# A change to a kernel

A Trainium2 kernel in raw Bass. Each change is traced through the code before it is run; then its result is given, and at the end why.

## The inputs

From the reference program:

~~~python
kernel_name = 'mk_flamingo_gated_d1_seqx_r8_4f330a'
~~~

The reference program's inputs, by name, type and shape:

~~~text
x: float32 [4, 256, 256]
ctx_1024: float32 [4, 64, 128]
mask_BxS2_bf1: bool [4, 64]
g_xattn: float32 [1]
g_ffn: float32 [1]
L0_xattn_Wq: float32 [256, 2048]
L0_xattn_Wk: float32 [128, 1024]
L0_xattn_Wv: float32 [128, 1024]
L0_xattn_Wo: float32 [2048, 256]
L0_ffn_gate_w: float32 [4, 256]
L0_ffn_w1: float32 [4, 512, 256]
L0_ffn_w3: float32 [4, 512, 256]
L0_ffn_w2: float32 [4, 256, 512]
L0_ffn_sw1: float32 [256, 256]
L0_ffn_sw3: float32 [256, 256]
L0_ffn_sw2: float32 [256, 256]
~~~

## The kernel

This version passes the check below. Parts that the changes do not touch are left out, as marked.

~~~python
import math
from contextlib import ExitStack
import concourse.bass as bass
from concourse import mybir
F32 = mybir.dt.float32
F32R = mybir.dt.float32r
BF16 = mybir.dt.bfloat16
I32 = mybir.dt.int32
U32 = mybir.dt.uint32
U8 = mybir.dt.uint8
ALU = mybir.AluOpType
ACT = mybir.ActivationFunctionType
AX = mybir.AxisListType
P = 128
NB, T, D = 4, 256, 256
S, DV = 64, 128
NH, NG, HD = 16, 8, 128
KD = D // P
NT = NB * T // P
TPB = T // P
NE, H, HS = 4, 512, 256
JE, JS = H // P, HS // P
NM = JS + NE * JE
SW = NH * S
KVQ = 2 * HD + 2 * D
UPC = 2 * KD * P
FFC = UPC + D
REG = 4 * SW * KD
NBLK = 2 * NT + NE - 1
NJ = NT
NCOL = NE * NJ + NE - 1
RS = 4
SCALE = float(HD) ** -0.5
# ... lines 34 to 40 stand in the diff
    eng.wait_ge(sem, n)
def build(nc, x, ctxT_kv0, mask, gates, kvq, wo, gwT, ffn, ident_c, before_c, out):
    with ExitStack() as ctx:
        def sb(name, shape, dt=F32):
            return ctx.enter_context(nc.sbuf_tensor(name, shape, dt))
        def sem(name):
            return ctx.enter_context(nc.semaphore(name))
        reg = sb("reg", [P, NB, REG], F32R)
        reg_at = nc.sbuf_base - NB * REG * 4
        def over(name, b, at, shape, dt):
            return nc.alloc_sbuf_tensor_at(name, shape, dt, offset=reg_at + (b * REG + at) * 4)
# ... lines 52 to 62 left out
        ident = sb("ident", [P, P])
        before = sb("before", [P, NE * NE])
# ... lines 65 to 84 left out
        mhalf = sb("mhalf", [P, NT])
        euler = sb("euler", [P, NT * NE])
# ... lines 87 to 91 left out
        lsub = sb("lsub", [P, NT, NE])
        lexp = sb("lexp", [P, NT, NE])
        lsum = sb("lsum", [P, NT])
        lrcp = sb("lrcp", [P, NT])
# ... lines 96 to 98 left out
        keep16 = sb("keep16", [P, NT, NE], BF16)
        keep = sb("keep", [P, NT, NE])
        rest = sb("rest", [P, NT, NE])
        comb = sb("comb", [P, NT * NE])
        cres = sb("cres", [P, NT * NE])
        place = sb("place", [P, NT * NE], I32)
        slot = sb("slot", [P, NT * NE], I32)
        blk = sb("blk", [P, NT * NE], I32)
        hit = sb("hit", [P, NT * NE, NJ], BF16)
        val = sb("val", [P, NT * NE, 5], BF16)
        iota_j = sb("iota_j", [P, P])
        iota_i = sb("iota_i", [P, NBLK])
        earlier = sb("earlier", [P, P], BF16)
        ones16 = sb("ones16", [P, P], BF16)
        ones4 = sb("ones4", [P, NE])
        from_end = sb("from_end", [P, NT])
# ... lines 115 to 121 stand in the diff
        col = sb("col", [P, NBLK], I32)
# ... lines 123 to 128 stand in the diff
        VO_hi = reg[:, :, 4 * SW:6 * SW].rearrange("p b (g n) -> p b g n", g=NG)
        VO_lo = reg[:, :, 6 * SW:8 * SW].rearrange("p b (g n) -> p b g n", g=NG)
        WE = JE * FFC
        e_hi = reg[:, :, 0:WE]
        e_lo = reg[:, :, WE:2 * WE]
        SP = 2 * WE
        spot = over("spot", 0, SP, [P, NT * NE, P], BF16)
        s_hid = over("s_hid", 1, SP, [P, 2, HS], F32)
        s_y = over("s_y", 1, SP + 512, [P, 2, D], F32)
        sT_hi = over("sT_hi", 1, SP + 1024, [P, 2, HS], F32R)
        sT_lo = over("sT_lo", 1, SP + 1536, [P, 2, HS], F32R)
        hT = over("hT", 2, SP, [P, 2, 2, H], F32R)
        hT_hi, hT_lo = hT[:, :, 0, :], hT[:, :, 1, :]
        sel = over("sel", 2, SP + 1024, [P, NT * NE, 5, NJ], BF16)
        gT_hi = over("gT_hi", 3, SP, [P, 2, KD * P], F32R)
        gT_lo = over("gT_lo", 3, SP + 512, [P, 2, KD * P], F32R)
        hid_f = over("hid_f", 3, SP + 1024, [P, 2, H], F32)
        x_blk = probs[:, 0, :].rearrange("p (s n) -> p s n", s=4)
        y_blk = probs[:, 1, :].rearrange("p (s n) -> p s n", s=4)
        raw_kvq = raw
        raw_wo = probs[:, 0, :].rearrange("p (s n) -> p s n", s=2)
        VT = probs[:, 1, 0:2 * NB * S].rearrange("p (s n) -> p s n", s=2)
# ... lines 151 to 156 left out
        x2d = nc.dram_tensor("x2d", (NT * P, D), F32, kind="Internal").ap()
        bankP, bankQ, bankR, bankS = [ctx.enter_context(nc.psum_tensor(f"bank{c}", [P, 2, 512], F32)) for c in "PQRS"]
        scores_ps = [bankP, bankQ]
        up_ps = [bankP, bankQ]
        su_ps = [bankP[:, 0, :], bankP[:, 1, :]]
# ... lines 162 to 172 stand in the diff
        ffn_ld = [sem(f"ffn_ld{i}") for i in range(RS)]
        prep = sem("prep")
        onerow_ok, tg_ok, made_ok = sem("onerow_ok"), sem("tg_ok"), sem("made_ok")
        gwhi_ok, gwlo_ok = sem("gwhi_ok"), sem("gwlo_ok")
        kv_ps, k_hi, kv_sb = sem("kv_ps"), sem("k_hi"), sem("kv_sb")
        wq_hi, wq_lo = sem("wq_hi"), sem("wq_lo")
# ... lines 179 to 184 left out
        sc_ps, mx_ok, sub_ok, exp_ok = sem("sc_ps"), sem("mx_ok"), sem("sub_ok"), sem("exp_ok")
        den_ok, rcp_ok, p_ok = sem("den_ok"), sem("rcp_ok"), sem("p_ok")
        pt_ps, pt_hi, pt_lo = sem("pt_ps"), sem("pt_hi"), sem("pt_lo")
        pv_ps, x1_ok, st2, mv2_ok = sem("pv_ps"), sem("x1_ok"), sem("st2"), sem("mv2_ok")
        vare2_ok, rstd2_ok, mrneg2_ok, xn2_ok = sem("vare2_ok"), sem("rstd2_ok"), sem("mrneg2_ok"), sem("xn2_ok")
        x2_ps, x2_hi, x2_lo = sem("x2_ps"), sem("x2_hi"), sem("x2_lo")
        x2_st = [sem(f"x2_st{i}") for i in range(2)]
# ... lines 192 to 199 stand in the diff
        xf_ok, base_st = sem("xf_ok"), sem("base_st")
        gx_ld = [sem(f"gx_ld{i}") for i in range(4)]
        g_ps, g_hi, g_lo = sem("g_ps"), sem("g_hi"), sem("g_lo")
        u_ps, h_silu, h_gate, h_ps, h_hi, h_lo, y_ps, y_ok, y_add = [sem(n) for n in (
            "u_ps", "h_silu", "h_gate", "h_ps", "h_hi", "h_lo", "y_ps", "y_ok", "y_add")]
# ... lines 205 to 269 left out
        def _(pe):
# ... lines 271 to 316 left out
            def scores_half(n, hf):
# ... lines 318 to 321 left out
                for k in range(KD):
                    mm = split3(pe, acc, xT_hi[:, k, cols(n)], xT_lo[:, k, cols(n)],
# ... lines 324 to 331 left out
            def turn_p(n, q):
                if q == 0:
                    pe.wait_ge(p_ok, n + 1)
                for g in range(NG // 2):
                    c = (q * NG // 2 + g) * P
                    mm = pe.transpose(bankR[:, q, g * P:(g + 1) * P], probs[:, n % 2, c:c + P], ident[:, :])
# ... lines 338 to 345 stand in the diff
                    mm = split3(pe, pv_acc[n], PT_hi[:, g, :], PT_lo[:, g, :], VO_hi[:, n // TPB, g, :], VO_lo[:, n // TPB, g, :],
                                g == 0, g == NG - 1)
                if q == 1:
                    mm.then_inc(pv_ps, 1)
            def attend_and_turn(n):
                for q in range(2):
                    attend(n, q)
                    if n + 1 < NT:
                        turn_p(n + 1, q)
                    if q == 0 and n >= 2:
                        gate_logits(n - 2)
# ... lines 357 to 362 left out
            def gate_logits(n):
                pe.wait_ge(x2_lo, n + 1)
                for k in range(KD):
                    for i, half in enumerate((xT_hi, xT_lo)):
                        mm = pe.matmul(turn_ps[:, 0:2 * NE], half[:, k, cols(n)], gw[:, k, :], start=k + i == 0, stop=k + i == KD)
                mm.then_inc(lg_ps, 1)
            def shared_up(n):
                pe.wait_ge(x2_lo, n + 1)
                wait(pe, s_gate, n - 1)
                mats = "p s (m k n) -> p k m s n"
                for k in range(KD):
                    mm = split3(pe, su_ps[n % 2], xT_hi[:, k, cols(n)], xT_lo[:, k, cols(n)],
                                w_hi[:, :, 0:UPC].rearrange(mats, m=2, k=KD)[:, k], w_lo[:, :, 0:UPC].rearrange(mats, m=2, k=KD)[:, k],
                                k == 0, k == KD - 1)
                mm.then_inc(s_up, 1)
            def shared_turn(n):
                pe.wait_ge(s_gate, n + 1)
                wait(pe, s_lo, n)
                for j in range(JS):
                    mm = pe.transpose(sh_ps[:, j * P:(j + 1) * P], s_hid[:, n % 2, j * P:(j + 1) * P], ident[:, :])
                mm.then_inc(s_ps, 1)
            def shared_down(n):
                pe.wait_ge(s_lo, n + 1)
                wait(pe, s_out, n)
                for j in range(JS):
                    o = slice(j * P, (j + 1) * P)
                    mm = split3(pe, sd_ps, sT_hi[:, n % 2, o], sT_lo[:, n % 2, o], w_hi[:, j, UPC:FFC], w_lo[:, j, UPC:FFC],
                                j == 0, j == JS - 1)
                mm.then_inc(s_dn, 1)
            def places(h):
                t0, t1 = GROUPS[h]
# ... lines 394 to 417 stand in the diff
                    pe.wait_ge(lg_rd, NT)
                wait(pe, g_lo, i)
                for k in range(KD):
# ... lines 421 to 428 stand in the diff
                wait(pe, h_gate, i - 1)
                hi = e_hi[:, bass.ds(e, 1), :].rearrange("p a (j c) -> p (a j) c", c=FFC)
                lo = e_lo[:, bass.ds(e, 1), :].rearrange("p a (j c) -> p (a j) c", c=FFC)
                for mat in range(2):
                    for k in range(KD):
                        o = (mat * KD + k) * P
                        mm = split3(pe, up_ps[i % 2][:, mat, :], gT_hi[:, i % 2, k * P:(k + 1) * P], gT_lo[:, i % 2, k * P:(k + 1) * P],
                                    hi[:, :, o:o + P], lo[:, :, o:o + P], k == 0, k == KD - 1)
# ... lines 437 to 445 stand in the diff
                wait(pe, y_ok, i)
                hi = e_hi[:, bass.ds(e, 1), :].rearrange("p a (j c) -> p (a j) c", c=FFC)
                lo = e_lo[:, bass.ds(e, 1), :].rearrange("p a (j c) -> p (a j) c", c=FFC)
                for j in range(JE):
                    o = slice(j * P, (j + 1) * P)
                    mm = split3(pe, y_acc, hT_hi[:, i % 2, o], hT_lo[:, i % 2, o], hi[:, j, UPC:FFC], lo[:, j, UPC:FFC],
# ... lines 452 to 488 left out
            for n in range(2, 5):
                scores(n + 3)
                attend_and_turn(n)
                turn_x2(n - 1)
            attend_and_turn(5)
# ... lines 494 to 554 stand in the diff
        @block.scalar
        def _(act):
            def split_wq(g, s, n):
                act.wait_ge(kvq_ld[s], (n + 1) * 16)
                wait(act, a_ps, (g - 1) * 2)
                act.copy(w_hi[:, s, 0:2 * D], raw_kvq[:, s, 2 * HD:KVQ]).then_inc(wq_hi, 1)
# ... lines 561 to 608 left out
            def split_w(m):
                s = (m + 2) % RS
                act.wait_ge(ffn_ld[s], (m // RS + 1) * 16)
                if m < JS:
                    act.wait_ge(a_ps, 2 * NG)
                    to = w_hi[:, m, :]
                else:
                    e, j = divmod(m - JS, JE)
                    act.wait_ge(sc_ps, (e + 1) * TPB)
                    to = e_hi[:, e, j * FFC:(j + 1) * FFC]
                act.copy(to, raw[:, s, :]).then_inc(wf_hi, 1)
# ... lines 620 to 627 left out
            def shared_out(n):
                act.wait_ge(s_dn, n + 1)
                wait(act, xf_ok, n - 1)
                act.activation(s_y[:, n % 2, :], sd_ps, ACT.Copy, scale=tg[:, 1:2]).then_inc(s_out, 1)
            def split_block(i):
                act.wait_ge(g_ps, i + 1)
                wait(act, u_ps, 2 * (i - 1))
                act.copy(gT_hi[:, i % 2, :], turn_ps[:, 0:D]).then_inc(g_hi, 1)
            def silu_block(i):
                act.wait_ge(u_ps, 2 * i + 1)
                wait(act, h_ps, i - 1)
                act.activation(hid_f[:, i % 2, :], up_ps[i % 2][:, 0, :], ACT.Silu).then_inc(h_silu, 1)
# ... lines 640 to 656 stand in the diff
            act.wait_ge(const_ld, 80)
            act.activation(tg[:, :], gates_sb[:, :], ACT.Tanh).then_inc(tg_ok, 1)
            act.copy(gw[:, :, 0:NE], gw_sb[:, :].rearrange("p (k e) -> p k e", k=KD)).then_inc(gwhi_ok, 1)
# ... lines 660 to 694 left out
            for n in range(2, 6):
# ... lines 696 to 698 left out
                split_w(2 * n)
                normal_x2(n - 1)
                split_w(2 * n + 1)
# ... lines 702 to 745 stand in the diff
        @block.vector
        def _(dve):
            def split_kv(g, s):
                dve.wait_ge(k_hi, g + 1)
                dve.tensor_tensor(KT_lo[:, s, :], bankP[:, s, 0:NB * S], KT_hi[:, s, :].bitcast(F32), ALU.subtract)
# ... lines 751 to 800 left out
            def reciprocal(n):
                dve.wait_ge(den_ok, n + 1)
                wait(dve, p_ok, n - 1)
                dve.reciprocal(rcp[:, n % 2, :], den[:, n % 2, :]).then_inc(rcp_ok, 1)
# ... lines 805 to 818 left out
            def add_attention(n):
                dve.wait_ge(pv_ps, n + 1)
                b = n // TPB
                dve.scalar_tensor_tensor(xtile(n), pv_acc[n], tga[:, b:b + 1], xtile(n), ALU.mult, ALU.add).then_inc(x1_ok, 1)
# ... lines 823 to 832 left out
            def read_logits(n):
                dve.wait_ge(lg_ps, n + 1)
                dve.tensor_reduce(logits[:, n, :], turn_ps[:, 0:2 * NE].rearrange("p (i e) -> p e i", i=2), AX.X, ALU.add).then_inc(lg_rd, 1)
            def shared_gate(n):
                dve.wait_ge(s_silu, n + 1)
                dve.tensor_tensor(s_hid[:, n % 2, :], su_ps[n % 2][:, HS:2 * HS], s_hid[:, n % 2, :], ALU.mult).then_inc(s_gate, 1)
            def shared_split(n):
                dve.wait_ge(s_hi, n + 1)
# ... lines 841 to 847 stand in the diff
                dve.wait_ge(lg_rd, t1)
                dve.wait_ge(made_ok, 2)
                dve.tensor_reduce(lmax[:, t0:t1], lg, AX.X, ALU.max).then_inc(route, 1)
                dve.tensor_tensor(pairs(gt), lg.unsqueeze(2).to_broadcast([P, nt, NE, NE]),
                                  lg.unsqueeze(3).to_broadcast([P, nt, NE, NE]), ALU.is_gt).then_inc(route, 1)
# ... lines 853 to 860 left out
                dve.wait_ge(route, k + 4)
                dve.tensor_tensor(gt[:, t0:t1, :], gt[:, t0:t1, :], eq[:, t0:t1, :], ALU.add).then_inc(route, 1)
                dve.wait_ge(route, k + 5)
                dve.tensor_reduce(rank[:, t0:t1, :], pairs(gt), AX.X, ALU.add).then_inc(route, 1)
                dve.wait_ge(route, k + 6)
# ... lines 866 to 953 stand in the diff
                dve.tensor_copy(tok[:, i:i + 1], tok_tab[:, bass.ds(c, 1)]).then_inc(tok_ok, 1)
            def split_block(i):
                dve.wait_ge(g_hi, i + 1)
                dve.tensor_tensor(gT_lo[:, i % 2, :], turn_ps[:, 0:D], gT_hi[:, i % 2, :].bitcast(F32), ALU.subtract).then_inc(g_lo, 1)
            def gate_block(i):
                dve.wait_ge(h_silu, i + 1)
                dve.wait_ge(u_ps, 2 * i + 2)
# ... lines 961 to 971 stand in the diff
            split_kv(0, 0)
# ... lines 973 to 1024 left out
            add_attention(0)
            statistics(0)
            aggregate(0)
            maximum(4)
            denominator(3)
# ... lines 1030 to 1039 stand in the diff
                    maximum(n + 3)
                denominator(n + 2)
                reciprocal(n + 2)
                split_p(n + 1, 0)
                read_logits(n - 2)
            split_p(6, 1)
            split_x2(4)
            add_attention(5)
            statistics(5)
# ... lines 1049 to 1110 stand in the diff
            def split_wq(g, s):
                pool.wait_ge(wq_hi, g + 1)
                pool.tensor_tensor(w_lo[:, s, 0:2 * D], raw_kvq[:, s, 2 * HD:KVQ], w_hi[:, s, 0:2 * D].bitcast(F32),
                                   ALU.subtract).then_inc(wq_lo, 1)
            def finish_x(h):
                t0, t1 = HALVES[h]
# ... lines 1117 to 1131 left out
            def split_w(m):
                pool.wait_ge(wf_hi, m + 1)
                if m < JS:
                    lo, hi = w_lo[:, m, :], w_hi[:, m, :]
                else:
                    e, j = divmod(m - JS, JE)
# ... lines 1138 to 1147 stand in the diff
            def gather(i):
                if i == 0:
                    for s in range(2):
                        pool.wait_ge(x2_st[s], 64)
                pool.wait_ge(tok_ok, i + 1)
                wait(pool, g_ps, i - 3)
                pool.indirect_dma_start(out=x_blk[:, i % 4, :], out_offset=None, in_=x2d[:, :],
                                        in_offset=bass.IndirectOffsetOnAxis(ap=tok[:, i:i + 1], axis=0),
                                        bounds_check=NT * P - 1).then_inc(gx_ld[i % 4], 16)
# ... lines 1157 to 1190 left out
            for n in range(2, 6):
                split_w(2 * n - 2)
                scale_x2(n - 1)
                split_w(2 * n - 1)
                normal_p(n + 2)
            split_w(10)
            scale_x2(5)
            split_w(11)
# ... lines 1199 to 1223 stand in the diff
    import concourse.bacc as bacc
    from concourse import mybir as _mybir
# ... lines 1226 to 1252 left out
    for name, v in arrays.items():
        v = np.ascontiguousarray(v)
        feed[f"{name}_dram"] = v
        args.append(nc.dram_tensor(f"{name}_dram", v.shape, _mybir.dt.from_np(v.dtype), kind="ExternalInput").ap())
# ... lines 1257 to 1260 left out
~~~

## The check

Each version is built for the chip and then run in the instruction-level simulator with its race detector on. The run must end, and the outputs must be finite and agree with the reference within bounds. A version can fail by a data race, a semaphore race, a deadlock, NaN or inf, wrong values, a read of memory that it has not written, or a refusal by the build. The simulator fills memory that was never written with NaN and refuses most reads of bytes that still belong to an earlier tile.

## Change 1, to the kernel above

~~~diff
--- before.py
+++ after.py
@@ -34,7 +34,8 @@
 EPS = 1e-5
 MASKED = 1e30
 HALVES = [(0, 4), (4, 8)]
-GROUPS = [(0, 6), (6, 8)]
+GROUPS = [(0, 4), (4, 8)]
+FIRST = (2 * 4 * P - NE * (P - 1) + P - 1) // P
 def wait(eng, sem, n):
     if isinstance(n, int) and n <= 0:
         return
@@ -115,7 +116,12 @@
         count_i = sb("count_i", [P, NE], I32)
         nblk = sb("nblk", [P, NE], I32)
         skip = sb("skip", [P, NE])
-        blk_end = sb("blk_end", [P, NE])
+        blk_end = sb("blk_end", [P, NE + 1])
+        full_end = sb("full_end", [P, NE + 1])
+        taken = sb("taken", [P, NE + 1])
+        ahead = sb("ahead", [P, NE])
+        left = sb("left", [P, NE])
+        warm = sb("warm", [P, 1])
         past = sb("past", [P, NBLK, NE])
         pskip = sb("pskip", [P, NBLK, NE])
         csum = sb("csum", [P, NBLK])
@@ -123,6 +129,7 @@
         exp_of = sb("exp_of", [P, NBLK], I32)
         tok_tab = sb("tok_tab", [P, NCOL], U32)
         wgt_tab = sb("wgt_tab", [P, NCOL])
+        wgt_first = sb("wgt_first", [P, NE * NJ])
         tok = sb("tok", [P, NBLK], U32)
         A_hi = reg[:, :, 0:2 * SW].rearrange("p b (k n) -> p k b n", k=KD)
         A_lo = reg[:, :, 2 * SW:4 * SW].rearrange("p b (k n) -> p k b n", k=KD)
@@ -162,11 +169,12 @@
         sh_ps, sd_ps = bankQ[:, 0, 0:HS], bankQ[:, 1, 0:D]
         turn_ps = bankS[:, 0, :]
         y_acc = bankS[:, 1, 0:D]
-        pv_acc = [bankP[:, 0, 0:D] if n == NT - 2 else y_acc for n in range(NT)]
-        place_ps = bankR[:, 0, 0:NT * NE].rearrange("p (t e) -> p t e", e=NE)
-        count_ps = bankS[:, 0, 0:NE]
-        tab_ps = bankR[:, 1, 0:NE * 5 * NJ].rearrange("p (e v j) -> p e v j", e=NE, v=5)
-        hid_ps = [bankR[:, 0, :], bankR[:, 1, :]]
+        pv_acc = [{NT - 3: bankP[:, 0, 0:D], NT - 2: bankP[:, 1, 0:D]}.get(n, y_acc) for n in range(NT)]
+        route_ps = [bankQ[:, 1, :], bankR[:, 1, :]]
+        place_ps = [b[:, 0:NT * NE].rearrange("p (t e) -> p t e", e=NE) for b in route_ps]
+        count_ps = [b[:, 64:64 + NE] for b in route_ps]
+        tab_ps = bankR[:, 1, 128:128 + NE * 5 * NJ].rearrange("p (e v j) -> p e v j", e=NE, v=5)
+        hid_ps = bankR[:, 0, :]
         ctx_ld, x_ld, const_ld = sem("ctx_ld"), sem("x_ld"), sem("const_ld")
         kvq_ld = [sem(f"kvq_ld{i}") for i in range(2)]
         wo_ld = [sem(f"wo_ld{i}") for i in range(2)]
@@ -192,8 +200,8 @@
         wf_hi, wf_lo = sem("wf_hi"), sem("wf_lo")
         lg_ps, lg_rd = sem("lg_ps"), sem("lg_rd")
         lsub_ok, lexp_ok, keep_ok, place_done = sem("lsub_ok"), sem("lexp_ok"), sem("keep_ok"), sem("place_done")
-        route, spot_ok, sel_ok, comb_ok, wpart = sem("route"), sem("spot_ok"), sem("sel_ok"), sem("comb_ok"), sem("wpart")
-        selw_ok, tok_ps, wgt_ps, cnt_ps, list_ok = sem("selw_ok"), sem("tok_ps"), sem("wgt_ps"), sem("cnt_ps"), sem("list_ok")
+        lists, route, spot_ok, sel_ok, comb_ok, wpart = sem("lists"), sem("route"), sem("spot_ok"), sem("sel_ok"), sem("comb_ok"), sem("wpart")
+        selw_ok, tok_ps, wgt_ps, settled, list_ok = sem("selw_ok"), sem("tok_ps"), sem("wgt_ps"), sem("settled"), sem("list_ok")
         tokt_ok, wgt_ok, tok_ok = sem("tokt_ok"), sem("wgt_ok"), sem("tok_ok")
         s_up, s_silu, s_gate, s_ps, s_hi, s_lo, s_dn, s_out = [sem(n) for n in (
             "s_up", "s_silu", "s_gate", "s_ps", "s_hi", "s_lo", "s_dn", "s_out")]
@@ -338,8 +346,8 @@
                 mm.then_inc(pt_ps, 1)
             def attend(n, q):
                 if q == 0:
-                    wait(pe, x1_ok, min(n, NT - 2))
-                    if n == NT - 2:
+                    wait(pe, x1_ok, n if n < NT - 3 else NT - 3 if n == NT - 1 else 0)
+                    if n == NT - 3:
                         pe.wait_ge(sub_ok, NT - 1)
                 pe.wait_ge(pt_lo, n * 2 + q + 1)
                 for g in range(q * NG // 2, (q + 1) * NG // 2):
@@ -394,24 +402,39 @@
                 pe.wait_ge(keep_ok, h + 1)
                 if h == 0:
                     pe.wait_ge(made_ok, 2)
-                    pe.wait_ge(pt_lo, 2 * NT)
-                pe.matmul(place_ps[:, t0:t1, :], earlier[:, :], keep16[:, t0:t1, :], start=h == 0, stop=False, skip_group_check=True)
+                    pe.wait_ge(sub_ok, NT)
+                else:
+                    pe.wait_ge(tokt_ok, 1)
+                pe.matmul(place_ps[h][:, t0:t1, :], earlier[:, :], keep16[:, t0:t1, :], start=True, stop=False, skip_group_check=True)
                 for t in range(t1 - 1):
                     a = max(t + 1, t0)
-                    mm = pe.matmul(place_ps[:, a:t1, :], ones16[:, :], keep16[:, t, :].unsqueeze(1).to_broadcast([P, t1 - a, NE]),
-                                   start=False, stop=t == t1 - 2, skip_group_check=True)
+                    pe.matmul(place_ps[h][:, a:t1, :], ones16[:, :], keep16[:, t, :].unsqueeze(1).to_broadcast([P, t1 - a, NE]),
+                              start=False, stop=t == t1 - 2, skip_group_check=True)
+                for t in range(t1):
+                    mm = pe.matmul(count_ps[h], ones16[:, :], keep16[:, t, :], start=False, stop=t == t1 - 1, skip_group_check=True)
                 mm.then_inc(place_done, 1)
-                if h == 1:
-                    for t in range(NT):
-                        mm = pe.matmul(count_ps, ones16[:, :], keep16[:, t, :], start=False, stop=t == NT - 1, skip_group_check=True)
-                    mm.then_inc(cnt_ps, 1)
-            def table(v0, v1, ready, done):
-                pe.wait_ge(ready, 1)
-                for t in range(NT):
+            def token_table(h):
+                pe.wait_ge(sel_ok, h + 1)
+                if h == 0:
+                    pe.wait_ge(pt_lo, 2 * NT)
+                else:
+                    pe.wait_ge(wgt_ok, 1)
+                for t in range(GROUPS[h][1]):
                     for e in range(NE):
-                        mm = pe.matmul(tab_ps[:, e, v0:v1, :], spot[:, t * NE + e, :], sel[:, t * NE + e, v0:v1, :],
-                                       start=t + e + v0 == 0, stop=t == NT - 1, skip_group_check=True)
-                mm.then_inc(done, 1)
+                        mm = pe.matmul(tab_ps[:, e, 0:2, :], spot[:, t * NE + e, :], sel[:, t * NE + e, 0:2, :],
+                                       start=t + e == 0, stop=t == GROUPS[h][1] - 1, skip_group_check=True)
+                mm.then_inc(tok_ps, 1)
+            def weight_table(h):
+                pe.wait_ge(selw_ok, h + 1)
+                if h == 0:
+                    pe.wait_ge(settled, 2)
+                else:
+                    pe.wait_ge(tokt_ok, 2)
+                for t in range(GROUPS[h][1]):
+                    for e in range(NE):
+                        mm = pe.matmul(tab_ps[:, e, 2:5, :], spot[:, t * NE + e, :], sel[:, t * NE + e, 2:5, :],
+                                       start=t + e == 0, stop=t == GROUPS[h][1] - 1, skip_group_check=True)
+                mm.then_inc(wgt_ps, 1)
             def turn_block(i):
                 pe.wait_ge(gx_ld[i % 4], 16 * (i // 4 + 1))
                 if i == 0:
@@ -421,8 +444,8 @@
                     mm = pe.transpose(turn_ps[:, k * P:(k + 1) * P], x_blk[:, i % 4, k * P:(k + 1) * P], ident[:, :])
                 mm.then_inc(g_ps, 1)
             def expert_of(i):
-                if i == 0:
-                    pe.wait_ge(list_ok, 1)
+                if i in (0, FIRST):
+                    pe.wait_ge(list_ok, 1 if i == 0 else 2)
                 return pe.value_load(exp_of[0:1, i:i + 1], min_val=0, max_val=NE - 1)
             def up_block(i, e):
                 pe.wait_ge(g_lo, i + 1)
@@ -437,9 +460,9 @@
                     mm.then_inc(u_ps, 1)
             def turn_hidden(i):
                 pe.wait_ge(h_gate, i + 1)
-                wait(pe, h_lo, i - 1)
+                wait(pe, h_lo, i)
                 for j in range(JE):
-                    mm = pe.transpose(hid_ps[i % 2][:, j * P:(j + 1) * P], hid_f[:, i % 2, j * P:(j + 1) * P], ident[:, :])
+                    mm = pe.transpose(hid_ps[:, j * P:(j + 1) * P], hid_f[:, i % 2, j * P:(j + 1) * P], ident[:, :])
                 mm.then_inc(h_ps, 1)
             def down_block(i, e):
                 pe.wait_ge(h_lo, i + 1)
@@ -494,61 +517,63 @@
             turn_x2(4)
             attend_and_turn(6)
             turn_x2(5)
-            attend_and_turn(7)
+            attend(7, 0)
+            gate_logits(5)
+            places(0)
+            attend(7, 1)
             turn_x2(6)
             pe.wait_ge(wf_lo, JS)
-            pe.wait_ge(sub_ok, NT)
             pe.wait_ge(x1_ok, NT - 1)
             shared_up(0)
             gate_logits(6)
             shared_up(1)
             shared_turn(0)
-            places(0)
             turn_x2(7)
+            shared_up(2)
+            shared_turn(1)
+            pe.wait_ge(settled, 1)
             shared_down(0)
             gate_logits(7)
-            shared_up(2)
-            shared_turn(1)
-            shared_down(1)
-            places(1)
             shared_up(3)
             shared_turn(2)
+            shared_down(1)
+            shared_up(4)
+            shared_turn(3)
             shared_down(2)
-            shared_up(4)
-            table(0, 2, sel_ok, tok_ps)
-            shared_turn(3)
-            shared_down(3)
+            token_table(0)
             shared_up(5)
             shared_turn(4)
-            shared_down(4)
+            shared_down(3)
             shared_up(6)
             shared_turn(5)
-            shared_down(5)
+            shared_down(4)
             shared_up(7)
             shared_turn(6)
-            shared_down(6)
+            shared_down(5)
+            places(1)
             turn_block(0)
             shared_turn(7)
+            shared_down(6)
+            e = [expert_of(0)]
             shared_down(7)
-            e = [expert_of(0)]
-            pe.wait_ge(wf_lo, NM - JE)
+            pe.wait_ge(wf_lo, NM)
             pe.wait_ge(s_out, NT)
             for i in range(NBLK):
                 if i + 1 < NBLK:
+                    turn_block(i + 1)
+                up_block(i, e[i])
+                if i + 1 < NBLK:
                     e.append(expert_of(i + 1))
-                if i == NJ:
-                    pe.wait_ge(wf_lo, NM)
-                up_block(i, e[i])
-                if i == 2:
-                    pe.wait_ge(wgt_ok, 1)
                 if i > 0:
                     turn_hidden(i - 1)
-                if i == 1:
-                    table(2, 5, selw_ok, wgt_ps)
-                if i + 1 < NBLK:
-                    turn_block(i + 1)
                 if i > 1:
                     down_block(i - 2, e[i - 2])
+                if i == 0:
+                    weight_table(0)
+                if i == 1:
+                    token_table(1)
+                if i == 4:
+                    weight_table(1)
             turn_hidden(NBLK - 1)
             down_block(NBLK - 2, e[NBLK - 2])
             down_block(NBLK - 1, e[NBLK - 1])
@@ -640,17 +665,18 @@
             def split_hidden(i):
                 act.wait_ge(h_ps, i + 1)
                 wait(act, y_ps, i - 1)
-                act.copy(hT_hi[:, i % 2, :], hid_ps[i % 2]).then_inc(h_hi, 1)
+                act.copy(hT_hi[:, i % 2, :], hid_ps).then_inc(h_hi, 1)
             def column_of(i):
-                if i == 0:
-                    act.wait_ge(list_ok, 1)
-                return act.value_load(col[0:1, i:i + 1], min_val=0, max_val=NCOL - 1)
+                if i in (0, FIRST):
+                    act.wait_ge(list_ok, 1 if i == 0 else 2)
+                return act.value_load(col[0:1, i:i + 1], min_val=0, max_val=(NE * NJ if i < FIRST else NCOL) - 1)
             def out_block(i, c):
                 act.wait_ge(y_ps, i + 1)
-                if i == 0:
-                    act.wait_ge(wgt_ok, 1)
+                if i in (0, FIRST):
+                    act.wait_ge(wgt_ok, 1 if i == 0 else 2)
                 wait(act, y_add, 16 * (i - 3))
-                act.activation(y_blk[:, i % 4, :], y_acc, ACT.Copy, scale=wgt_tab[:, bass.ds(c, 1)]).then_inc(y_ok, 1)
+                act.activation(y_blk[:, i % 4, :], y_acc, ACT.Copy,
+                               scale=(wgt_first if i < FIRST else wgt_tab)[:, bass.ds(c, 1)]).then_inc(y_ok, 1)
             split_wq(0, 0, 0)
             split_k(0, 0)
             heads(0)
@@ -702,44 +728,46 @@
                 split_p(n + 1, 0)
             split_p(6, 1)
             split_x2(4)
+            act.activation(warm[:, :], mhalf[:, 0:1], ACT.Silu)
             split_w(12)
             normal_x2(5)
-            split_w(13)
             split_p(7, 0)
             split_p(7, 1)
             split_x2(5)
+            split_w(13)
             normal_x2(6)
-            split_w(14)
             split_x2(6)
             shared_silu(0)
             normal_x2(7)
-            split_w(15)
             shared_silu(1)
+            split_w(14)
             shared_split(0)
             split_x2(7)
             shared_silu(2)
-            shared_out(0)
             shared_split(1)
-            split_w(16)
+            split_w(15)
             for n in range(3, NT):
                 shared_silu(n)
-                shared_out(n - 2)
+                shared_out(n - 3)
                 shared_split(n - 1)
-            split_w(17)
-            shared_out(NT - 2)
+                if n < 5:
+                    split_w(13 + n)
+            shared_out(NT - 3)
             split_block(0)
             shared_split(NT - 1)
+            shared_out(NT - 2)
             shared_out(NT - 1)
             c = [column_of(0)]
             for i in range(NBLK):
+                if i + 1 < NBLK:
+                    split_block(i + 1)
                 silu_block(i)
                 if i > 0:
                     split_hidden(i - 1)
-                if i + 1 < NBLK:
-                    split_block(i + 1)
-                    c.append(column_of(i + 1))
                 if i > 1:
                     out_block(i - 2, c[i - 2])
+                if i + 1 < NBLK:
+                    c.append(column_of(i + 1))
             split_hidden(NBLK - 1)
             out_block(NBLK - 2, c[NBLK - 2])
             out_block(NBLK - 1, c[NBLK - 1])
@@ -841,7 +869,7 @@
                 dve.tensor_tensor(sT_lo[:, n % 2, :], sh_ps, sT_hi[:, n % 2, :].bitcast(F32), ALU.subtract).then_inc(s_lo, 1)
             def choose(h):
                 t0, t1 = GROUPS[h]
-                k, nt = h * 9, t1 - t0
+                k, nt = h * 10, t1 - t0
                 lg = logits[:, t0:t1, :]
                 def pairs(ap):
                     return ap[:, t0:t1, :].rearrange("p t (e j) -> p t e j", e=NE)
@@ -866,88 +894,108 @@
                 dve.tensor_scalar(keep16[:, t0:t1, :], rank[:, t0:t1, :], 2.0, None, ALU.is_lt).then_inc(keep_ok, 1)
                 dve.tensor_scalar(rest[:, t0:t1, :], rank[:, t0:t1, :], 2.0, None, ALU.is_ge).then_inc(wpart, 1)
                 dve.tensor_scalar(keep[:, t0:t1, :], rank[:, t0:t1, :], 2.0, tg[:, 1:2], ALU.is_lt, ALU.mult).then_inc(wpart, 1)
-                dve.wait_ge(wpart, h * 3 + 1)
+                dve.wait_ge(wpart, h * 8 + 1)
                 dve.tensor_tensor(rest[:, t0:t1, :], rest[:, t0:t1, :], from_end[:, t0:t1].unsqueeze(2).to_broadcast([P, nt, NE]),
                                   ALU.mult).then_inc(wpart, 1)
             def settle(h):
                 t0, t1 = GROUPS[h]
                 a, z = t0 * NE, t1 * NE
-                k = h * 9 + 6
+                k = h * 10 + 6
                 dve.wait_ge(place_done, h + 1)
-                dve.wait_ge(wpart, h * 3 + 3)
-                dve.tensor_tensor(place[:, a:z].rearrange("p (t e) -> p t e", e=NE), place_ps[:, t0:t1, :], rest[:, t0:t1, :],
+                dve.wait_ge(wpart, h * 8 + 3)
+                dve.tensor_tensor(place[:, a:z].rearrange("p (t e) -> p t e", e=NE), place_ps[h][:, t0:t1, :], rest[:, t0:t1, :],
                                   ALU.add).then_inc(route, 1)
+                dve.tensor_scalar(count_i[:, :], count_ps[h], float(h * (P - 1)), None, ALU.add).then_inc(settled, 1)
                 dve.wait_ge(route, k + 1)
                 dve.tensor_scalar(slot[:, a:z], place[:, a:z], P - 1, None, ALU.bitwise_and).then_inc(route, 1)
                 dve.tensor_scalar(blk[:, a:z], place[:, a:z], 7, None, ALU.logical_shift_right).then_inc(route, 1)
-            def spots(t0, t1):
+            def spots(h, t0, t1):
                 a, z = t0 * NE, t1 * NE
-                dve.wait_ge(route, 9 if t1 <= GROUPS[0][1] else 18)
+                dve.wait_ge(route, h * 10 + 9)
                 dve.tensor_tensor(spot[:, a:z, :], iota_j[:, :].unsqueeze(1).to_broadcast([P, z - a, P]),
                                   slot[:, a:z].unsqueeze(2).to_broadcast([P, z - a, P]), ALU.is_equal).then_inc(spot_ok, 1)
-            def select():
-                n = NT * NE
-                dve.wait_ge(route, 18)
-                dve.tensor_tensor(hit[:, :, :], iota_j[:, 0:NJ].unsqueeze(1).to_broadcast([P, n, NJ]),
-                                  blk[:, :].unsqueeze(2).to_broadcast([P, n, NJ]), ALU.is_equal).then_inc(route, 1)
-                dve.wait_ge(route, 19)
-                dve.wait_ge(spot_ok, 4)
-                dve.tensor_tensor(sel[:, :, 0:2, :], hit[:, :, :].unsqueeze(2).to_broadcast([P, n, 2, NJ]),
-                                  val[:, :, 0:2].unsqueeze(3).to_broadcast([P, n, 2, NJ]), ALU.mult).then_inc(sel_ok, 1)
-            def weigh():
-                n = NT * NE
-                k = 6
-                dve.wait_ge(lexp_ok, 1)
-                dve.tensor_reduce(lsum[:, :], lexp[:, :, :], AX.X, ALU.add).then_inc(wpart, 1)
+            def select(h):
+                a, z = GROUPS[h][0] * NE, GROUPS[h][1] * NE
+                n = z - a
+                dve.tensor_tensor(hit[:, a:z, :], iota_j[:, 0:NJ].unsqueeze(1).to_broadcast([P, n, NJ]),
+                                  blk[:, a:z].unsqueeze(2).to_broadcast([P, n, NJ]), ALU.is_equal).then_inc(route, 1)
+                dve.wait_ge(route, h * 10 + 10)
+                dve.wait_ge(spot_ok, 2 * h + 2)
+                dve.tensor_tensor(sel[:, a:z, 0:2, :], hit[:, a:z, :].unsqueeze(2).to_broadcast([P, n, 2, NJ]),
+                                  val[:, a:z, 0:2].unsqueeze(3).to_broadcast([P, n, 2, NJ]), ALU.mult).then_inc(sel_ok, 1)
+            def weigh(h):
+                t0, t1 = GROUPS[h]
+                a, z = t0 * NE, t1 * NE
+                n, k = z - a, h * 8 + 3
+                dve.wait_ge(lexp_ok, h + 1)
+                dve.tensor_reduce(lsum[:, t0:t1], lexp[:, t0:t1, :], AX.X, ALU.add).then_inc(wpart, 1)
                 dve.wait_ge(wpart, k + 1)
-                dve.reciprocal(lrcp[:, :], lsum[:, :]).then_inc(wpart, 1)
+                dve.reciprocal(lrcp[:, t0:t1], lsum[:, t0:t1]).then_inc(wpart, 1)
                 dve.wait_ge(wpart, k + 2)
-                dve.tensor_tensor(lexp[:, :, :], lexp[:, :, :], lrcp[:, :].unsqueeze(2).to_broadcast([P, NT, NE]),
+                dve.tensor_tensor(lexp[:, t0:t1, :], lexp[:, t0:t1, :], lrcp[:, t0:t1].unsqueeze(2).to_broadcast([P, t1 - t0, NE]),
                                   ALU.mult).then_inc(wpart, 1)
                 dve.wait_ge(wpart, k + 3)
-                dve.tensor_tensor(comb[:, :].rearrange("p (t e) -> p t e", e=NE), lexp[:, :, :], keep[:, :, :],
+                dve.tensor_tensor(comb[:, a:z].rearrange("p (t e) -> p t e", e=NE), lexp[:, t0:t1, :], keep[:, t0:t1, :],
                                   ALU.mult).then_inc(wpart, 1)
                 dve.wait_ge(wpart, k + 4)
-                dve.tensor_copy(val[:, :, 2], comb[:, :]).then_inc(wpart, 1)
+                dve.tensor_copy(val[:, a:z, 2], comb[:, a:z]).then_inc(wpart, 1)
                 dve.wait_ge(wpart, k + 5)
-                dve.tensor_tensor(cres[:, :], comb[:, :], val[:, :, 2], ALU.subtract).then_inc(comb_ok, 1)
-                dve.wait_ge(comb_ok, 1)
-                dve.tensor_copy(val[:, :, 3], cres[:, :]).then_inc(comb_ok, 1)
-                dve.wait_ge(comb_ok, 2)
-                dve.tensor_tensor(val[:, :, 4], cres[:, :], val[:, :, 3], ALU.subtract).then_inc(comb_ok, 1)
-                dve.wait_ge(comb_ok, 3)
-                dve.tensor_tensor(sel[:, :, 2:5, :], hit[:, :, :].unsqueeze(2).to_broadcast([P, n, 3, NJ]),
-                                  val[:, :, 2:5].unsqueeze(3).to_broadcast([P, n, 3, NJ]), ALU.mult).then_inc(selw_ok, 1)
-            def list_blocks():
-                k = 19
-                dve.wait_ge(cnt_ps, 1)
-                dve.tensor_scalar(count_i[:, :], count_ps, float(P - 1), None, ALU.add).then_inc(route, 1)
-                dve.wait_ge(route, k + 1)
-                dve.tensor_scalar(nblk[:, :], count_i[:, :], 7, None, ALU.logical_shift_right).then_inc(route, 1)
-                dve.wait_ge(route, k + 2)
-                dve.tensor_tensor_scan(blk_end[:, :], ones4[:, :], nblk[:, :], 0.0, ALU.mult, ALU.add).then_inc(route, 1)
-                dve.tensor_scalar(skip[:, :], nblk[:, :], -1.0, float(NJ), ALU.mult, ALU.add).then_inc(route, 1)
-                dve.wait_ge(route, k + 3)
-                dve.tensor_tensor(past[:, :, :], iota_i[:, :].unsqueeze(2).to_broadcast([P, NBLK, NE]),
-                                  blk_end[:, :].unsqueeze(1).to_broadcast([P, NBLK, NE]), ALU.is_ge).then_inc(route, 1)
-                dve.wait_ge(route, k + 5)
-                dve.tensor_tensor(pskip[:, :, :], past[:, :, :], skip[:, :].unsqueeze(1).to_broadcast([P, NBLK, NE]),
-                                  ALU.mult).then_inc(route, 1)
+                dve.tensor_tensor(cres[:, a:z], comb[:, a:z], val[:, a:z, 2], ALU.subtract).then_inc(comb_ok, 1)
+                dve.wait_ge(comb_ok, h * 3 + 1)
+                dve.tensor_copy(val[:, a:z, 3], cres[:, a:z]).then_inc(comb_ok, 1)
+                dve.wait_ge(comb_ok, h * 3 + 2)
+                dve.tensor_tensor(val[:, a:z, 4], cres[:, a:z], val[:, a:z, 3], ALU.subtract).then_inc(comb_ok, 1)
+                dve.wait_ge(comb_ok, h * 3 + 3)
+                dve.tensor_tensor(sel[:, a:z, 2:5, :], hit[:, a:z, :].unsqueeze(2).to_broadcast([P, n, 3, NJ]),
+                                  val[:, a:z, 2:5].unsqueeze(3).to_broadcast([P, n, 3, NJ]), ALU.mult).then_inc(selw_ok, 1)
+            def list_first():
+                dve.wait_ge(settled, 1)
+                dve.tensor_scalar(nblk[:, :], count_i[:, :], 7, None, ALU.logical_shift_right).then_inc(lists, 1)
+                dve.wait_ge(lists, 1)
+                dve.tensor_tensor_scan(blk_end[:, 1:], ones4[:, :], nblk[:, :], 0.0, ALU.mult, ALU.add).then_inc(lists, 1)
+                dve.wait_ge(lists, 2)
+                dve.tensor_scalar(full_end[:, 1:], blk_end[:, 1:], float(FIRST), None, ALU.min).then_inc(lists, 1)
+                dve.wait_ge(lists, 3)
+                dve.tensor_tensor(taken[:, 0:NE], full_end[:, 1:], full_end[:, 0:NE], ALU.subtract).then_inc(lists, 1)
+                dve.tensor_tensor(past[:, 0:FIRST, :], iota_i[:, 0:FIRST].unsqueeze(2).to_broadcast([P, FIRST, NE]),
+                                  full_end[:, 1:].unsqueeze(1).to_broadcast([P, FIRST, NE]), ALU.is_ge).then_inc(lists, 1)
+                dve.wait_ge(lists, 4)
+                dve.tensor_scalar(skip[:, :], taken[:, 0:NE], -1.0, float(NJ), ALU.mult, ALU.add).then_inc(lists, 1)
+                dve.tensor_tensor(ahead[:, :], taken[:, 1:], taken[:, 0:NE], ALU.subtract).then_inc(lists, 1)
+                list_end(0, FIRST, 0.0, 7)
+            def list_rest():
+                dve.wait_ge(settled, 2)
+                dve.tensor_scalar(nblk[:, :], count_i[:, :], 7, None, ALU.logical_shift_right).then_inc(lists, 1)
+                dve.wait_ge(lists, 11)
+                dve.tensor_tensor(left[:, :], nblk[:, :], taken[:, 0:NE], ALU.subtract).then_inc(lists, 1)
+                dve.wait_ge(lists, 12)
+                dve.tensor_tensor_scan(blk_end[:, 1:], ones4[:, :], left[:, :], 0.0, ALU.mult, ALU.add).then_inc(lists, 1)
+                dve.scalar_tensor_tensor(skip[:, :], ahead[:, :], float(NJ), left[:, :], ALU.add, ALU.subtract).then_inc(lists, 1)
+                dve.wait_ge(lists, 13)
+                n = NBLK - FIRST
+                dve.tensor_tensor(past[:, FIRST:, :], iota_i[:, 0:n].unsqueeze(2).to_broadcast([P, n, NE]),
+                                  blk_end[:, 1:].unsqueeze(1).to_broadcast([P, n, NE]), ALU.is_ge).then_inc(lists, 1)
+                list_end(FIRST, NBLK, taken[:, 0:1], 15)
+            def list_end(i0, i1, base, k):
+                n = i1 - i0
+                dve.wait_ge(lists, k)
+                dve.tensor_tensor(pskip[:, i0:i1, :], past[:, i0:i1, :], skip[:, :].unsqueeze(1).to_broadcast([P, n, NE]),
+                                  ALU.mult).then_inc(lists, 1)
                 with nc.allow_low_precision("small whole numbers"):
-                    dve.tensor_reduce(exp_of[:, :], past[:, :, 0:NE - 1], AX.X, ALU.add).then_inc(route, 1)
-                dve.wait_ge(route, k + 6)
-                dve.tensor_reduce(csum[:, :], pskip[:, :, :], AX.X, ALU.add).then_inc(route, 1)
-                dve.wait_ge(route, k + 8)
-                dve.tensor_tensor(col[:, :], csum[:, :], iota_i[:, :], ALU.add).then_inc(list_ok, 1)
-            def read_tokens():
-                dve.wait_ge(tok_ps, 1)
+                    dve.tensor_reduce(exp_of[:, i0:i1], past[:, i0:i1, 0:NE - 1], AX.X, ALU.add).then_inc(lists, 1)
+                dve.wait_ge(lists, k + 1)
+                dve.tensor_reduce(csum[:, i0:i1], pskip[:, i0:i1, :], AX.X, ALU.add).then_inc(lists, 1)
+                dve.wait_ge(lists, k + 3)
+                dve.scalar_tensor_tensor(col[:, i0:i1], csum[:, i0:i1], base, iota_i[:, 0:n], ALU.add, ALU.add).then_inc(list_ok, 1)
+            def read_tokens(h):
+                dve.wait_ge(tok_ps, h + 1)
                 with nc.allow_low_precision("small whole numbers"):
                     dve.tensor_reduce(tok_tab[:, 0:NE * NJ].rearrange("p (e j) -> p e j", e=NE),
                                       tab_ps[:, :, 0:2, :].rearrange("p e v j -> p e j v"), AX.X, ALU.add).then_inc(tokt_ok, 1)
-                dve.wait_ge(tokt_ok, 1)
-            def read_weights():
-                dve.wait_ge(wgt_ps, 1)
-                dve.tensor_reduce(wgt_tab[:, 0:NE * NJ].rearrange("p (e j) -> p e j", e=NE),
+                dve.wait_ge(tokt_ok, h + 1)
+            def read_weights(h):
+                dve.wait_ge(wgt_ps, h + 1)
+                dve.tensor_reduce((wgt_first, wgt_tab)[h][:, 0:NE * NJ].rearrange("p (e j) -> p e j", e=NE),
                                   tab_ps[:, :, 2:5, :].rearrange("p e v j -> p e j v"), AX.X, ALU.add).then_inc(wgt_ok, 1)
             def tokens_of(i):
                 c = dve.value_load(col[0:1, i:i + 1], min_val=0, max_val=NCOL - 1)
@@ -961,11 +1009,13 @@
                 dve.tensor_tensor(hid_f[:, i % 2, :], up_ps[i % 2][:, 1, :], hid_f[:, i % 2, :], ALU.mult).then_inc(h_gate, 1)
             def split_hidden(i):
                 dve.wait_ge(h_hi, i + 1)
-                dve.tensor_tensor(hT_lo[:, i % 2, :], hid_ps[i % 2], hT_hi[:, i % 2, :].bitcast(F32), ALU.subtract).then_inc(h_lo, 1)
+                dve.tensor_tensor(hT_lo[:, i % 2, :], hid_ps, hT_hi[:, i % 2, :].bitcast(F32), ALU.subtract).then_inc(h_lo, 1)
             dve.memset(onerow[:, :].bitcast(F32), 0.0).then_inc(prep, 1)
             dve.wait_ge(prep, 1)
             dve.memset(onerow[0:1, :].bitcast(F32), 1.0).then_inc(onerow_ok, 1)
             dve.memset(ones4[:, :], 1.0)
+            dve.memset(full_end[:, 0:1], 0.0)
+            dve.memset(taken[:, NE:], 0.0)
             dve.memset(wgt_tab[:, NE * NJ:], 0.0)
             dve.memset(mhalf[:, :], -0.5)
             dve.memset(euler[:, :], math.e).then_inc(mhalf_ok, 1)
@@ -1030,10 +1080,10 @@
             reciprocal(3)
             split_p(2, 0)
             for n in range(2, 6):
+                add_attention(n - 1)
                 less_max(n + 2)
                 split_p(n, 1)
                 split_x2(n - 2)
-                add_attention(n - 1)
                 statistics(n - 1)
                 aggregate(n - 1)
                 if n + 3 < NT:
@@ -1049,62 +1099,73 @@
             aggregate(5)
             split_p(7, 0)
             read_logits(4)
+            choose(0)
             split_p(7, 1)
             split_x2(5)
             add_attention(6)
             statistics(6)
             aggregate(6)
             read_logits(5)
+            settle(0)
             add_attention(7)
             statistics(7)
             aggregate(7)
             split_x2(6)
             shared_gate(0)
-            choose(0)
             read_logits(6)
+            spots(0, 0, 2)
             shared_gate(1)
             shared_split(0)
             split_x2(7)
-            settle(0)
-            spots(0, 2)
-            read_logits(7)
-            choose(1)
+            spots(0, 2, 4)
             shared_gate(2)
             shared_split(1)
-            spots(2, 4)
-            settle(1)
-            spots(6, 8)
+            read_logits(7)
+            select(0)
+            list_first()
             shared_gate(3)
             shared_split(2)
-            spots(4, 6)
-            select()
+            read_tokens(0)
+            tokens_of(0)
+            tokens_of(1)
             shared_gate(4)
             shared_split(3)
-            list_blocks()
-            read_tokens()
-            tokens_of(0)
+            tokens_of(2)
+            tokens_of(3)
             shared_gate(5)
             shared_split(4)
-            for i in range(1, 4):
-                tokens_of(i)
+            tokens_of(4)
+            weigh(0)
             shared_gate(6)
             shared_split(5)
+            choose(1)
             shared_gate(7)
             shared_split(6)
             split_block(0)
             shared_split(7)
+            settle(1)
             for i in range(NBLK):
+                if i + 1 < NBLK:
+                    split_block(i + 1)
                 gate_block(i)
                 if i == 0:
-                    weigh()
+                    spots(1, 4, 6)
+                    spots(1, 6, 8)
+                    select(1)
+                    read_weights(0)
                 if i > 0:
                     split_hidden(i - 1)
                 if i == 1:
-                    read_weights()
-                if i + 1 < NBLK:
-                    split_block(i + 1)
-                if i + 4 < NBLK:
-                    tokens_of(i + 4)
+                    list_rest()
+                    read_tokens(1)
+                    tokens_of(FIRST)
+                    tokens_of(FIRST + 1)
+                if i == 2:
+                    weigh(1)
+                if i == 4:
+                    read_weights(1)
+                if i > 1 and i + FIRST < NBLK:
+                    tokens_of(i + FIRST)
             split_hidden(NBLK - 1)
         @block.gpsimd
         def _(pool):
@@ -1138,10 +1199,11 @@
                     pool.wait_ge(pv_ps, (e + 1) * TPB)
                     lo, hi = (w[:, e, j * FFC:(j + 1) * FFC] for w in (e_lo, e_hi))
                 pool.tensor_tensor(lo, raw[:, (m + 2) % RS, :], hi.bitcast(F32), ALU.subtract).then_inc(wf_lo, 1)
-            def raise_e():
-                pool.wait_ge(lsub_ok, len(GROUPS))
-                pool.tensor_tensor(lexp[:, :, :], euler[:, :].rearrange("p (t e) -> p t e", e=NE),
-                                   lsub[:, :, :], ALU.pow).then_inc(lexp_ok, 1)
+            def raise_e(h):
+                t0, t1 = GROUPS[h]
+                pool.wait_ge(lsub_ok, h + 1)
+                pool.tensor_tensor(lexp[:, t0:t1, :], euler[:, t0 * NE:t1 * NE].rearrange("p (t e) -> p t e", e=NE),
+                                   lsub[:, t0:t1, :], ALU.pow).then_inc(lexp_ok, 1)
             def add_shared(n):
                 pool.wait_ge(s_out, n + 1)
                 pool.tensor_tensor(xtile(n), xtile(n), s_y[:, n % 2, :], ALU.add).then_inc(xf_ok, 1)
@@ -1199,25 +1261,26 @@
             scale_x2(6)
             split_w(12)
             scale_x2(7)
+            raise_e(0)
             split_w(13)
+            split_w(14)
+            split_w(15)
             add_shared(0)
             add_shared(1)
-            for i in range(4):
-                gather(i)
-            add_shared(2)
-            add_shared(3)
-            raise_e()
-            add_shared(4)
-            add_shared(5)
-            add_shared(6)
-            add_shared(7)
+            gather(0)
+            gather(1)
+            split_w(16)
+            gather(2)
+            gather(3)
+            split_w(17)
+            for n in range(2, NT):
+                add_shared(n)
             gather(4)
-            for m in range(NM - JE, NM):
-                split_w(m)
+            raise_e(1)
             for i in range(NBLK):
                 scatter(i)
-                if i + 5 < NBLK:
-                    gather(i + 5)
+                if i + FIRST < NBLK:
+                    gather(i + FIRST)
 def kernel(x, ctx_1024, mask_BxS2_bf1, g_xattn, g_ffn, L0_xattn_Wq, L0_xattn_Wk, L0_xattn_Wv, L0_xattn_Wo,
            L0_ffn_gate_w, L0_ffn_w1, L0_ffn_w3, L0_ffn_w2, L0_ffn_sw1, L0_ffn_sw3, L0_ffn_sw2):
     import numpy as np
~~~

### Trace

1. Hunks in order.
- Constants: GROUPS becomes (0,4),(4,8). FIRST = (1024-508+127)//128 = 643//128 = 5. NBLK = 19, NJ = 8, NCOL = 35.
- SBUF: `blk_end` widened; `full_end`, `taken`, `ahead`, `left`, `warm`, `wgt_first` added.
- PSUM: `pv_acc` for tile 5 is bankP half 0 and for tile 6 bankP half 1. `place_ps`/`count_ps` sit in bankQ half 1 (h=0) and bankR half 1 (h=1). `tab_ps` is bankR half 1, columns 128:288. `hid_ps` is a single buffer, bankR half 0.
- Semaphores: `lists` and `settled` are new; `cnt_ps` is gone.
- PE: `attend` waits, `places`, two tables run twice, `expert_of`, `turn_hidden`, a new order.
- ACT: `column_of`, `out_block`, a warm-up Silu, a new order.
- DVE: per-group routing, `list_first`/`list_rest`, two new memsets, a new order.
- Pool: `raise_e(h)`, a new order.

2. Attention banks. Tile 5 writes bankP half 0 after `pe.wait_ge(sub_ok, NT - 1)`, value 7, so scores tile 6, the last on bankP, has been read by then. Tile 6 adds no wait; the same 7 covers the other half. Tile 7 returns to `y_acc` and waits x1_ok 5, the read of tile 4, its last user. `shared_up(0)` and `shared_up(1)` overwrite both bankP halves after x1_ok 7, which covers tiles 5 and 6. Ordered.

3. Does `add_attention(n - 1)`, moved first in the DVE loop, form a cycle? At n=5 it needs pv_ps 5, that is attend(4,1), which needs pt_lo 10 from `split_p(4, 1)`, issued in DVE trip 4. In between PE does turn_p(5,0) and gate_logits(2); its x2_lo 3 comes from `split_x2(2)`, trip 4. The p_ok for tile 5 hangs on `reciprocal(5)`, trip 3. No cycle there. For n=2 some feeding lines are left out.

4. `places(0)` before attend(7,1). It needs keep_ok 1; `choose(0)` stands on DVE after read_logits(4), fed by gate_logits(4) inside attend_and_turn(6). gate_logits(5) needs x2_lo 6, from `split_x2(5)`, after choose(0) and `split_p(7, 1)`; neither needs attend(7,1). bankQ half 1 is free through `pe.wait_ge(sub_ok, NT)`.

5. Accumulation bits. In places the first matmul has start=True, clearing the bank's bits; the count columns 64:68 then overwrite once and add. This is the Trainium skill's PSUM page: start clears the bits of the whole bank, not the data. In bankR half 1 could a start break an open group? The order is token_table(0); places(1) after `tokt_ok, 1`; weight_table(0) after `settled, 2`; token_table(1) after `wgt_ok, 1`; weight_table(1) after `tokt_ok, 2`. Each group is read before the next start. The settled increment follows the place read on DVE, whose queue the skill calls strict FIFO, and sits on an engine instruction. `shared_down(0)`, which takes bankQ half 1, stands behind `settled, 1`.

6. Semaphore sums. route per group: choose 6, settle 3, hit 1, so 10; select(0) precedes choose(1), so bases 0 and 10 and the waits 9, 10, 19, 20 agree. wpart: choose 3 plus weigh 5 = 8, and weigh(0) precedes choose(1); waits 9 and 11 agree. comb_ok is 3 per group, spot_ok 2 per group. lists: nblk 1, scan 2, full_end 3, taken 4, past 5, skip 6, ahead 7, pskip 8, exp_of 9, csum 10; then nblk 11, left 12, scan 13, skip 14, past 15, pskip 16, exp_of 17, csum 18. `list_end(…, 7)` waits 7, 8, 10 and the other 15, 16, 18. All match.

7. The list values. With 1024 first-group picks over 4 experts, full blocks are at least (1024-508)/128 = 4.03, hence 5. So the five taken blocks are final: later places continue past them. First part: col = i + sum(NJ - taken) over past experts, below 32, within `wgt_first`. Rest: skip = taken[e+1] - taken[e] + NJ - left[e], base taken[0], which telescopes to e*NJ + taken[e] + offset. With all experts past, taken[4]=0 gives 32 + i' - sum(left); the total is 16 to 19, so at most 32+13-11 = 34, inside NCOL. The count adds 0 for h=0 (floor) and 127 for h=1 (ceiling). Values stand.

8. New memsets without increments: `full_end[:, 0:1]` and `taken[:, NE:]` precede the `mhalf_ok` increment, and DVE later waits on increments of its own that come after. `warm` reads `mhalf` on ACT with no printed mhalf_ok wait; ACT's earlier split work and the exp behind less_max sit behind much later DVE results, though those wait lines are left out. `warm` is read by nobody.

9. Shared phase. PE shared_down(1) needs s_out 1: ACT issues shared_out(0) after shared_silu(3), and PE issued shared_up(3) first. shared_down(2) needs s_out 2, shared_out(1) after shared_silu(4), and shared_up(4) precedes it. Pool's add_shared(0) waits for split_w(15), which ACT issues before shared_silu(3). Pool then blocks in gather(0) on tokens_of(0), behind read_tokens(0), behind token_table(0), behind shared_down(2); none needs xf_ok beyond 0. gather(2) and (3) need tokens_of(3), after shared_split(3), fed by shared_turn(3), issued. shared_out(4) needs xf_ok 3; by then Pool has passed gather(3) and split_w(17), which ACT did at n=4. places(1) needs choose(1), behind shared_split(5), whose shared_turn(5) is earlier on PE. The load queue of `raw` is left out.

10. Expert loop. Trip 0: turn_block(1) waits g_lo 1; weight_table(0) needs selw_ok 1, done before. DVE then does spots, select(1), read_weights(0). Trip 1: turn_hidden(0), then token_table(1) with sel_ok 2 and wgt_ok 1, both from DVE trip 0. DVE reaches read_tokens(1) after split_hidden(0), which needs turn_hidden(0), already issued. Trip 2: weigh(1) needs raise_e(1), behind gather(4), which needs g_ps 1. Trip 4: turn_block(5) needs gather(5), behind scatter(0), behind out_block(0) in ACT trip 2; tokens_of(5) was DVE trip 1. weight_table(1) has selw_ok 2 from trip 2. out_block(5), trip 7, waits wgt_ok 2 from DVE trip 4. Last: tokens_of(18) in trip 13, gather(18) after scatter(13).

11. Single `hid_ps`: `wait(pe, h_lo, i)` makes PE wait until DVE, which follows ACT through h_hi, has read block i-1. gT buffers: ACT split_block(i+1) waits u_ps 2i, the end of up_block(i-1).

12. Overlays: spots for tiles 4 to 7 write spot[16:32] while weight_table(0) reads 0:16; sel[…,2:5] and [0:2] parts are disjoint from what PE reads. `read_tokens(1)` rewrites `tok_tab` after tokens_of(4) on the same engine, with waits between. SBUF grows by a few hundred bytes; the total cannot be formed.

13. Operand rules: the PSUM reads take one PSUM input each and Pool touches none; `col` takes an fp32 pointer scalar, and the weight tables are fp32.

14. Weighed: no fault found. The riskiest new access is the reuse of bankR half 1 by five groups; `pe.wait_ge(settled, 2)` and the tokt_ok/wgt_ok waits close it. What remains open is unseen load order and space. The forecast is a pass.

Verdict before the run: it passes the check (chance of passing: 82 in 100).

### Result

The version read memory that it had not written, or went out of bounds.

~~~text
RuntimeError: Attempt to read data for sbuf tensor hT_54 (id: 93) accessed memory that's potentially conflicting with
  - sel_55 (line 52, 
~~~

## Trying a fix

The message, cut after "(line 52,", reports a read of `hT` whose bytes conflict with `sel`. In block 2 of `reg`, `hT` covers words SP to SP + 2048, and its slot 1 starts at SP + 1024. There `sel` takes 32 * 5 * 8 BF16, which is 640 words, all inside slot 1. In trip 2 DVE runs `split_hidden(1)`, then the moved `weigh(1)` writes `sel[:, 16:32, 2:5]` over `hT_hi`, which `down_block(1)` reads in trip 3. `weight_table(1)` would still read `sel` in trip 4. Step 12 missed this overlay. The last use of `sel` must precede `h_ps` 2, which releases ACT's write of slot 1. All four spare areas of `reg` are full, so reordering is chosen over moving `sel`, as it needs no space.

~~~diff
--- before.py
+++ after.py
@@ -565,4 +565,6 @@
                 if i + 1 < NBLK:
                     e.append(expert_of(i + 1))
+                if i == 2:
+                    weight_table(1)
                 if i > 0:
                     turn_hidden(i - 1)
@@ -573,6 +575,4 @@
                 if i == 1:
                     token_table(1)
-                if i == 4:
-                    weight_table(1)
             turn_hidden(NBLK - 1)
             down_block(NBLK - 2, e[NBLK - 2])
@@ -1161,5 +1161,4 @@
                     tokens_of(FIRST)
                     tokens_of(FIRST + 1)
-                if i == 2:
                     weigh(1)
                 if i == 4:
~~~

`weigh(1)` now ends DVE trip 1, and `weight_table(1)` precedes `turn_hidden(1)` on PE, so slot 1 is written only after the last read of `sel`. No cycle appears: `weigh(1)` needs `raise_e(1)`, behind `gather(4)` and `g_ps` 1, and `read_tokens(1)` needs only the table of PE trip 1. The wpart, comb_ok and wgt_ps counts stay, and no space is added. The remaining risk is a fault the early stop hid, such as in the list values or the unprinted waits. Chance of passing: 82 in 100.

The patched version passed the check.

The pass confirms that the early end of `sel` removes the conflict, with no deadlock or race reported; it was not run on a chip. This cures the fault and keeps both routing groups. It shortens the distance between `weigh(1)` and `weight_table(1)` from two trips to one: PE now waits for `selw_ok` 2 before `turn_hidden(1)`. The printed code shows no second place to mend.

## Why change 1 failed

Rule, from the code: `hT` and `sel` are overlays of one region, so `sel` must be dead before the odd `hT` slot is filled, or its bytes must lie elsewhere.

The kernel before the change ran `weigh()` in trip 0 and `table(2, 5, …)` in trip 1, ahead of `turn_hidden(1)`. That order protected the slot.

The result on a chip would be wrong too (not run): the same bytes are overwritten there.

The trace in hindsight. Step 12 went wrong: "sel[…,2:5] and [0:2] parts are disjoint from what PE reads". It compared `sel` only with itself and `spot`, and never added up the `over(...)` extents, though `hT` and `sel` are declared two lines apart.

Step 10 had the decisive facts: weigh(1) in trip 2, `weight_table(1)` in trip 4. Set beside `hT_hi[:, i % 2, :]` for i = 1, written in trip 2, they show two live tenants of one slot. Step 11 checked the reuse of `hid_ps` and gT but not of hT.

Step 14 therefore ranked the PSUM bank as the riskiest place and found no fault; that conclusion was false. The patched version leaves the counts of step 6 as they were, since only the trips of `weigh(1)` and `weight_table(1)` move.

To carry over. When a change moves the write or last read of a buffer later, or the first write of the other tenant earlier, and the two are placed over each other at hand-set offsets, add up both extents and compare the trip of its last use with the first trip that fills the overlapping slot.
